# A change to a kernel

A Trainium2 kernel in Tile for eight cores. Each change is traced through the code before it is run; then its result is given, and at the end why.

## The inputs

From the reference program:

~~~python
kernel_name = 'mk_sandwich_d1_jaxref_r8_72153a'
~~~

The reference program's inputs, by name, type and shape, before any split over the cores:

~~~text
L0_attn_x: bfloat16 [2, 2048, 128]
L0_attn_wq: bfloat16 [128, 1024]
L0_attn_wk_down: bfloat16 [128, 64]
L0_attn_wv_down: bfloat16 [128, 64]
L0_attn_wk_up: bfloat16 [32, 128]
L0_attn_wv_up: bfloat16 [32, 128]
L0_attn_wo: bfloat16 [1024, 128]
L0_ffn_w1_w: bfloat16 [512, 128]
L0_ffn_w1_s: bfloat16 [512]
L0_ffn_w2_w: bfloat16 [512, 128]
L0_ffn_w2_s: bfloat16 [512]
L0_ffn_h1_w: bfloat16 [512, 512]
L0_ffn_h1_s: bfloat16 [512]
L0_ffn_h2_w: bfloat16 [512, 512]
L0_ffn_h2_s: bfloat16 [512]
L0_ffn_w3_w: bfloat16 [128, 512]
L0_ffn_w3_s: bfloat16 [128]
~~~

## The kernel

This version passes the check below.

~~~python
import numpy as np
import concourse.bass as bass
import concourse.tile as tile
from concourse import mybir
from concourse.libnrt import PhysicalAddress, get_dma_mask_from_physical, logical_to_physical_core_id
ACT = mybir.ActivationFunctionType
ALU = mybir.AluOpType
F32 = mybir.dt.float32
BF16 = mybir.dt.bfloat16
EPS = 1e-5
SCALE = 128.0 ** -0.5
def _mask(src, dst):
    return 0xFFFF if src == dst else get_dma_mask_from_physical(src, dst)
def _phys(arm, r):
    return logical_to_physical_core_id(arm.logical - arm.logical % 8 + r, arm.node_id_4)
def root_of(arm):
    dst = _phys(arm, 0)
    return PhysicalAddress.from_phys(dst, node_id=arm.node_id_4), _mask(_phys(arm, arm.logical % 8), dst)
def total_inc(arm):
    return sum(_mask(_phys(arm, r), _phys(arm, 0)).bit_count() for r in range(8))
def input_shard_spec():
    return {"L0_attn_x": ("core_a", None, None)}
def kernel(tc, ins, outs):
    nc = tc.nc
    V, S, G, PE = nc.vector, nc.scalar, nc.gpsimd, nc.tensor
    out = outs[0]
    x = ins["L0_attn_x"]
    import contextlib
    st = contextlib.ExitStack()
    with st:
        cp = st.enter_context(tc.sbuf_pool(name="const", bufs=1))
        wk = st.enter_context(tc.sbuf_pool(name="work", bufs=2))
        pp = st.enter_context(tc.sbuf_pool(name="probs", bufs=4))
        ps_stack = contextlib.ExitStack()
        ps_v = st.enter_context(tc.psum_pool(name="ps_v", bufs=1))
        ps_m = st.enter_context(tc.psum_pool(name="ps_m", bufs=3))
        ps_s = ps_stack.enter_context(tc.psum_pool(name="ps_s", bufs=2))
        def const(shape, dt, name):
            return cp.tile(shape, dt, name=name)
        def misc(shape, dt):
            return ps_m.tile(shape, dt, name="misc", tag="misc")
        x_sb = [const([128, 4, 128], BF16, f"x{j}") for j in range(4)]
        xv = x[0].rearrange("(j p c) d -> j p c d", j=4, p=128)
        wq_sb = const([128, 1024], BF16, "wq")
        wkd = const([128, 64], BF16, "wkd")
        wvd = const([128, 64], BF16, "wvd")
        wku = const([32, 128], BF16, "wku")
        wvu = const([32, 128], BF16, "wvu")
        wo_sb = const([128, 8, 128], BF16, "wo")
        nc.scalar.dma_start(out=wq_sb[:], in_=ins["L0_attn_wq"][:, :])
        nc.sync.dma_start(out=x_sb[0][:], in_=xv[0])
        nc.sync.dma_start(out=x_sb[1][:], in_=xv[1])
        nc.scalar.dma_start(out=wku[:], in_=ins["L0_attn_wk_up"][:, :])
        nc.sync.dma_start(out=wkd[:], in_=ins["L0_attn_wk_down"][:, :])
        nc.sync.dma_start(out=wvd[:], in_=ins["L0_attn_wv_down"][:, :])
        wn, sc = {}, {}
        for n in ("w1", "w2", "h1", "h2"):
            sc[n] = const([128, 4], BF16, f"{n}s")
            nc.sync.dma_start(out=sc[n][:], in_=ins[f"L0_ffn_{n}_s"].rearrange("(p t) -> p t", t=4))
        s3 = const([128, 1], BF16, "s3")
        nc.sync.dma_start(out=s3[:], in_=ins["L0_ffn_w3_s"].rearrange("(p t) -> p t", t=1))
        nc.sync.dma_start(out=x_sb[2][:], in_=xv[2])
        nc.sync.dma_start(out=x_sb[3][:], in_=xv[3])
        nc.sync.dma_start(out=wvu[:], in_=ins["L0_attn_wv_up"][:, :])
        nc.sync.dma_start(out=wo_sb[:], in_=ins["L0_attn_wo"].rearrange("(h e) d -> e h d", e=128))
        for n in ("w1", "w2", "h1", "h2"):
            src = ins[f"L0_ffn_{n}_w"]
            wn[n] = const([128, 4, src.shape[1]], BF16, f"{n}n")
            nc.sync.dma_start(out=wn[n][:], in_=src.rearrange("(p t) i -> p t i", t=4))
        w3n = const([128, 512], BF16, "w3n")
        nc.sync.dma_start(out=w3n[:], in_=ins["L0_ffn_w3_w"][:, :])
        order = tc.manual_schedule(engines={mybir.EngineType.PE, mybir.EngineType.Activation,
                                            mybir.EngineType.DVE, mybir.EngineType.Pool})
        order.__enter__()
        cpe = PE.snap(PE.partition_id() % 4, min_val=0, max_val=3)
        heat_ps = ps_v.tile([128, 512], F32, name="pv")
        def heat(k, n=512):
            for _ in range(k):
                PE.matmul(heat_ps[:, 0:n].rearrange("p (a q) -> p a q", q=128), lhsT=ident[:],
                          rhs=ident[:, None, :].to_broadcast([128, n // 128, 128]), start=True, stop=True)
        ident = const([128, 128], BF16, "ident")
        nhalf = const([128, 4], F32, "nhalf")
        epst = const([128, 1], F32, "epst")
        wk4 = const([128, 2, 2, 32], BF16, "wk4")
        wqk = const([128, 4, 2, 2, 32], BF16, "wqk")
        warm = const([128, 2], F32, "warm")
        KT = [const([128, 512], BF16, f"KT{j}") for j in range(4)]
        QT = [const([128, 4, 128], BF16, f"QT{j}") for j in range(4)]
        VL = [const([128, 4, 2, 33], BF16, f"VL{j}") for j in range(4)]
        dg = [[const([128, 2, 4, 128], BF16, f"dg{a}{t}") for t in range(4)] for a in range(2)]
        mask4 = const([128, 4, 32], BF16, "mask4")
        mask = const([128, 32], BF16, "mask")
        gat = const([128, 4, 8, 128], BF16, "gat")
        res = const([128, 4, 128], BF16, "res")
        V.memset(ident[:], 1.0)
        V.memset(epst[:], EPS)
        S.activation(warm[:, 0:1], epst[:], ACT.Sqrt)
        G.affine_select(out=ident[:], in_=ident[:], compare_op=ALU.is_equal, fill=0.0,
                        base=0, pattern=[[-1, 128]], channel_multiplier=1)
        V.memset(mask4[:], 1.0)
        V.memset(nhalf[:], -0.5)
        V.memset(wk4[:], 0.0)
        for t in range(1, 4):
            V.memset(dg[0][t][:, :, :, 0:32 * t], 0.0)
        cidx = V.snap(V.partition_id() % 4, min_val=0, max_val=3)
        def late_consts():
            G.memset(wqk[:].bitcast(F32), 0.0)
            for j in range(4):
                G.memset(VL[j][:, :, :, 32:33], 1.0)
            for cp_ in range(4):
                blk = mask4[32 * cp_:32 * cp_ + 32]
                G.affine_select(out=blk, in_=blk, compare_op=ALU.is_ge, fill=0.0,
                                base=-cp_, pattern=[[1, 4], [4, 32]], channel_multiplier=-4)
        def late_memsets():
            for t in range(1, 4):
                V.memset(dg[1][t][:, :, :, 0:32 * t], 0.0)
        def gat_memset(j):
            G.memset(gat[:, j].bitcast(F32), 0.0)
        wkuT = const([128, 32], BF16, "wkuT")
        wqT = const([128, 8, 128], BF16, "wqT")
        def wq_trans(hh):
            t = misc([128, 4, 128], BF16)
            for h in range(4):
                PE.transpose(t[:, h, :], wq_sb[:, (4 * hh + h) * 128:(4 * hh + h + 1) * 128], ident[:])
            S.copy(wqT[:, 4 * hh:4 * hh + 4, :], t[:])
        def wku_trans():
            t = misc([128, 512], BF16)
            PE.transpose(t[:, 0:32], wku[:], ident[0:32, 0:32])
            V.tensor_copy(wkuT[:], t[:, 0:32])
        def wqk_mm():
            t = misc([128, 2, 4, 32], F32)
            for h in range(8):
                PE.matmul(t[:, h // 4, h % 4, :], lhsT=wqT[:, h, :], rhs=wkuT[:], start=True, stop=True)
            S.copy(wqk[:, :, :, 0, :], t[:].rearrange("p g r l -> p r g l"))
        wvuT = const([128, 32], BF16, "wvuT")
        wvo = const([128, 2, 128], BF16, "wvo")
        def prep_wvo():
            t = misc([128, 512], BF16)
            PE.transpose(t[:, 0:32], wvu[:], ident[0:32, 0:32])
            V.tensor_copy(wvuT[:], t[:, 0:32])
            yield
            t = misc([128, 2, 128], F32)
            for h in range(8):
                g, r = h // 4, h % 4
                PE.matmul(t[32 * r:32 * r + 32, g, :], lhsT=wvuT[:], rhs=wo_sb[:, h, :], start=True, stop=True)
            m = wk.tile([128, 2], F32, name="wvom")
            V.tensor_reduce(m[:], t[:], axis=mybir.AxisListType.X, op=ALU.add)
            V.tensor_scalar(m[:], m[:], -1.0 / 128, None, op0=ALU.mult)
            for g in range(2):
                V.tensor_scalar(wvo[:, g, :], t[:, g, :], m[:, g:g + 1], None, op0=ALU.add)
            yield
        wT = {n: const([128, 4, 128], BF16, f"{n}T") for n in ("w1", "w2", "w3")}
        for n in ("h1", "h2"):
            wT[n] = const([128, 4, 4, 128], BF16, f"{n}T")
        def prep_ffn(n):
            if n == "w3":
                dgm = const([128, 128], BF16, "dg_w3")
                G.tensor_tensor(dgm[:], ident[:], s3[:].to_broadcast([128, 128]), op=ALU.mult)
                cen = const([128, 128], BF16, "cen_w3")
                G.memset(cen[:], -1.0 / 128)
                G.tensor_tensor(cen[:], cen[:], s3[:].to_broadcast([128, 128]), op=ALU.mult)
                yield
                t = misc([128, 4, 128], F32)
                wv = w3n[:].rearrange("d (p t) -> d t p", t=4)
                for ti in range(4):
                    PE.matmul(t[:, ti, :], lhsT=wv[:, ti, :], rhs=dgm[:], start=True, stop=False)
                    PE.matmul(t[:, ti, :], lhsT=wv[:, ti, :], rhs=cen[:], start=False, stop=True)
                V.tensor_copy(wT[n][:], t[:])
                yield
                return
            dgm = const([128, 4, 128], BF16, f"dg_{n}")
            if n == "w2":
                s = const([128, 4], BF16, "w2sh")
                G.tensor_scalar(s[:], sc[n][:], 0.5, None, op0=ALU.mult)
            else:
                s = sc[n]
            for t in range(4):
                G.tensor_tensor(dgm[:, t, :], ident[:], s[:, t:t + 1].to_broadcast([128, 128]), op=ALU.mult)
            yield
            if n in ("w1", "w2"):
                t = misc([128, 4, 128], F32)
                for to in range(4):
                    PE.matmul(t[:, to, :], lhsT=wn[n][:, to, :], rhs=dgm[:, to, :], start=True, stop=True)
                V.tensor_copy(wT[n][:], t[:])
                yield
            else:
                for ti in range(4):
                    t = misc([128, 4, 128], F32)
                    for to in range(4):
                        wv = wn[n][:, to, :].rearrange("o (p t) -> o t p", t=4)
                        PE.matmul(t[:, to, :], lhsT=wv[:, ti, :], rhs=dgm[:, to, :], start=True, stop=True)
                    V.tensor_copy(wT[n][:, ti], t[:])
                    yield
        def rstd_of(var_ap, n, nm):
            r = wk.tile([128, n], F32, name=f"r_{nm}")
            e = wk.tile([128, n], F32, name=f"e_{nm}")
            V.tensor_scalar(e[:], var_ap, EPS, None, op0=ALU.add)
            G.tensor_tensor(r[:], e[:], nhalf[:, 0:n], op=ALU.pow)
            return r
        st0 = [const([128, 4, 6], F32, f"stt{j}") for j in range(4)]
        mv0 = [const([128, 4, 2], F32, f"mv0{j}") for j in range(4)]
        r0 = [const([128, 4], F32, f"r0{j}") for j in range(4)]
        xns = [const([128, 4, 128], BF16, f"xn{j}") for j in range(4)]
        xnTs = [const([128, 4, 4, 32], BF16, f"xnT{j}") for j in range(4)]
        def bn(j, cs):
            for c in cs:
                V.bn_stats(st0[j][:, c, :], x_sb[j][:, c, :])
        def aggr(j):
            for c in range(4):
                V.bn_aggr(mv0[j][:, c, :], st0[j][:, c, :])
        def sqrt_rstd(j):
            S.activation(r0[j][:], mv0[j][:, :, 1], ACT.Sqrt, bias=epst[:, 0:1])
        def norm(j):
            for c in range(4):
                V.tensor_scalar(xns[j][:, c, :], x_sb[j][:, c, :], mv0[j][:, c, 0:1], r0[j][:, c:c + 1],
                                op0=ALU.subtract, op1=ALU.mult)
        def trans(j):
            tp = misc([128, 4, 128], BF16)
            for c in range(4):
                PE.transpose(tp[:, c, :], xns[j][:, c, :], ident[:])
            V.tensor_copy(xnTs[j][:], tp[:].rearrange("d c (t p) -> d t c p", t=4))
        def kproj(j):
            kp = misc([128, 512], F32)
            PE.matmul(kp[:], lhsT=wk4[:].rearrange("p a b l -> p (a b l)"),
                      rhs=xnTs[j][:].rearrange("d t c p -> d (t c p)"), start=True, stop=True)
            return kp
        def qproj(j, split=False):
            qp = misc([128, 4, 128], F32)
            qb = misc([128, 4, 128], F32) if split else qp
            for r_ in range(4):
                PE.matmul((qp if r_ < 2 else qb)[:, r_, :].rearrange("p (t i) -> p t i", t=4),
                          lhsT=wqk[:, r_].rearrange("p a b l -> p (a b l)"),
                          rhs=xnTs[j][:, :, bass.ds(cpe, 1), :].rearrange("d t o p -> d t (o p)"),
                          start=True, stop=True)
            if split:
                S.copy(QT[j][:, 2:4], qb[:, 2:4])
                V.tensor_copy(QT[j][:, 0:2], qp[:, 0:2])
            else:
                V.tensor_copy(QT[j][:], qp[:])
        def vproj(j):
            vp = misc([128, 4, 2, 32], F32)
            for t in range(4):
                PE.matmul(vp[:, t].rearrange("k g l -> k (g l)"), lhsT=xnTs[j][:, t].rearrange("d c p -> d (c p)"),
                          rhs=wvd[:], start=True, stop=True)
            V.tensor_copy(VL[j][:, :, :, 0:32], vp[:])
        def kfull(j):
            kp = kproj(j)
            V.tensor_copy(KT[j][:], kp[:])
        def stats0(j):
            bn(j, range(4))
            aggr(j)
            e = wk.tile([128, 4], F32, name="e_ln0")
            V.tensor_scalar(e[:], mv0[j][:, :, 1], EPS, None, op0=ALU.add)
            G.tensor_tensor(r0[j][:], e[:], nhalf[:], op=ALU.pow)
        x2s = [const([128, 128], F32, f"x2_{j}") for j in range(4)]
        xfT = [const([128, 128], BF16, f"xfT{j}") for j in range(4)]
        def stats(src, nm):
            s6 = wk.tile([128, 6], F32, name="s6")
            mv = wk.tile([128, 2], F32, name=f"mv{nm}")
            V.bn_stats(s6[:], src)
            V.bn_aggr(mv[:], s6[:])
            return mv, rstd_of(mv[:, 1:2], 1, nm)
        def post(j):
            on = ons[j]
            tp = misc([128, 2, 128], BF16)
            for g in range(2):
                PE.transpose(tp[:, g, :], on[:, 4 * g:4 * g + 4, :].rearrange("q r l -> q (r l)"), ident[:])
            onT = wk.tile([128, 2, 128], BF16, name="onT")
            V.tensor_copy(onT[:], tp[:])
            yield
            yield
            ap_ = misc([128, 128], F32)
            for g in range(2):
                PE.matmul(ap_[:], lhsT=onT[:, g, :], rhs=wvo[:, g, :], start=(g == 0), stop=(g == 1))
            _, r = stats(ap_[:], "ln1")
            yield
            yield
            V.scalar_tensor_tensor(x2s[j][:], ap_[:], r[:, 0:1],
                                   x_sb[j][:, bass.ds(cidx, 1), :].rearrange("p o d -> p (o d)"),
                                   op0=ALU.mult, op1=ALU.add)
            mv, r = stats(x2s[j][:], "ln2")
            yield
            yield
            xf = wk.tile([128, 128], BF16, name="xf")
            V.tensor_scalar(xf[:], x2s[j][:], mv[:, 0:1], r[:, 0:1], op0=ALU.subtract, op1=ALU.mult)
            yield
            yield
            tp = misc([128, 128], BF16)
            PE.transpose(tp[:], xf[:], ident[:])
            V.tensor_copy(xfT[j][:], tp[:])
            yield
        hA = [const([128, 4, 128], BF16, f"hA{j}") for j in range(4)]
        def ffn1(j):
            pa = misc([128, 4, 128], F32)
            for t in range(4):
                PE.matmul(pa[:, t, :], lhsT=wT["w1"][:, t, :], rhs=xfT[j][:], start=True, stop=True)
            yield
            pb = misc([128, 4, 128], F32)
            for t in range(4):
                PE.matmul(pb[:, t, :], lhsT=wT["w2"][:, t, :], rhs=xfT[j][:], start=True, stop=True)
            th = wk.tile([128, 4, 128], F32, name="th")
            S.activation(th[:], pa[:], ACT.Tanh, scale=0.5)
            u = wk.tile([128, 4, 128], F32, name="u")
            V.scalar_tensor_tensor(u[:], th[:], 1.0, pa[:], op0=ALU.add, op1=ALU.mult)
            V.tensor_tensor(hA[j][:], u[:], pb[:], op=ALU.mult)
            yield
        tail_pool = []
        def big():
            return tail_pool[0].tile([128, 4, 128], F32, name="big")
        hG = {}
        def hid_mm(n, j, src, ph):
            for to in range(4):
                for ti in range(4):
                    PE.matmul(ph[:, to, :], lhsT=wT[n][:, ti, to, :], rhs=src[:, ti, :],
                              start=(ti == 0), stop=(ti == 3))
        def hid_gelu(n, j, ph):
            hG[n, j] = wk.tile([128, 4, 128], BF16, name=f"g{n}")
            S.activation(hG[n, j][:], ph[:], ACT.Gelu)
        def out_mm(j):
            pf = misc([128, 128], F32)
            for ti in range(4):
                PE.matmul(pf[:], lhsT=hG["h2", j][:, ti, :], rhs=wT["w3"][:, ti, :], start=(ti == 0), stop=(ti == 3))
            return pf
        def out_stats(pf):
            return stats(pf[:], "ln3")[1]
        def out_res(j, pf, r):
            V.scalar_tensor_tensor(res[:, j, :], pf[:], r[:, 0:1], x2s[j][:], op0=ALU.mult, op1=ALU.add)
        def hid_split(n, src):
            pa, pb = big(), big()
            ph = [pa[:, 0, :], pa[:, 1, :], pb[:, 0, :], pb[:, 1, :]]
            def mm(to, ti):
                PE.matmul(ph[to], lhsT=wT[n][:, ti, to, :], rhs=src[:, ti, :],
                          start=(ti == 0 and to % 2 == 0), stop=(ti == 3), skip_group_check=True)
            for ti in range(2):
                for to in range(4):
                    mm(to, ti)
            for to in range(4):
                for ti in range(2, 4):
                    mm(to, ti)
            g = const([128, 4, 128], BF16, f"last{n}")
            S.activation(g[:, 0:2], pa[:, 0:2], ACT.Gelu)
            S.activation(g[:, 2:4], pb[:, 0:2], ACT.Gelu)
            return g
        steps = []
        for j in range(4):
            dt = [(j, j, t, True) for t in range(4)]
            ot = [(j, k, t, False) for k in range(j) for t in range(4)]
            seq = ot[:4] + [e for p in zip(dt, ot[4:8]) for e in p] + ot[8:] if j > 1 else ot + dt
            steps += [(*e, i == 0, i == len(seq) - 1) for i, e in enumerate(seq)]
        N = len(steps)
        sps, Ps, pvs, ons = {}, {}, {}, {}
        def emit_s(n):
            j, jk, t, diag, first, last = steps[n]
            q0 = 32 * t if diag else 0
            w = 4 * (128 - q0)
            sps[n] = ps_s.tile([128, 2, 512], F32, name="sps")
            for g in range(2):
                PE.matmul(sps[n][:, g, 0:w], lhsT=KT[jk][64 * g:64 * g + 64, t * 128:(t + 1) * 128],
                          rhs=QT[j][64 * g:64 * g + 64, :, q0:128], start=True, stop=True)
        def emit_exp(n):
            j, jk, t, diag, first, last = steps[n]
            q0 = 32 * t if diag else 0
            w = 4 * (128 - q0)
            P = dg[j % 2][t] if diag else pp.tile([128, 2, 4, 128], BF16, name="P")
            Ps[n] = P
            S.activation(P[:, :, :, q0:128], sps[n][:, :, 0:w].rearrange("k g (r q) -> k g r q", r=4),
                         ACT.Exp, scale=SCALE)
            if diag:
                pm = P[:, :, :, q0:q0 + 32].rearrange("k g r q -> k (g r) q")
                G.tensor_tensor(pm, pm, mask[:, None, :].to_broadcast([128, 8, 32]), op=ALU.mult)
        def emit_pv(n):
            j, jk, t, diag, first, last = steps[n]
            if first:
                pvs[j] = ps_v.tile([128, 512], F32, name="pv")
            pvt = pvs[j]
            pv = pvt[:, 0:264].rearrange("p (h e) -> p h e", h=8)
            for h in range(8):
                g, r = h // 4, h % 4
                PE.matmul(pv[:, h, :], lhsT=Ps[n][:, g, r, :], rhs=VL[jk][:, t, g, :],
                          start=(first and h == 0), stop=last, skip_group_check=True)
            PE.matmul(pvt[:, 264:392], lhsT=ident[:], rhs=ident[:], start=False, stop=True, skip_group_check=True)
            if last:
                rc = wk.tile([128, 8], F32, name="rc")
                V.reciprocal(rc[:], pv[:, :, 32])
                on = const([128, 8, 32], BF16, f"on{j}")
                V.tensor_tensor(on[:], pv[:, :, 0:32], rc[:, :, None].to_broadcast([128, 8, 32]), op=ALU.mult)
                ons[j] = on
        def run(g):
            for _ in g:
                pass
        def chain(*gs):
            for g in gs:
                yield from g
        def call(f, *a):
            f(*a)
            yield
        def blanks(k):
            for _ in range(k):
                yield
        def U(f, *a):
            return lambda: f(*a)
        def dve_rstd(j):
            e = wk.tile([128, 4], F32, name="e_ln0")
            V.tensor_scalar(e[:], mv0[j][:, :, 1], EPS, None, op0=ALU.add)
            G.tensor_tensor(r0[j][:], e[:], nhalf[:], op=ALU.pow)
        wvo_g = prep_wvo()
        wg = {n: prep_ffn(n) for n in ("w1", "w2", "h1", "h2", "w3")}
        late_consts()
        heat(6)
        bn(0, range(4))
        aggr(0)
        sqrt_rstd(0)
        wq_trans(0)
        bn(1, [0])
        V.reciprocal(r0[0][:], r0[0][:])
        V.tensor_copy(wk4[:, :, 0, :], wkd[:].rearrange("p (g l) -> p g l", g=2))
        next(wg["w1"])
        wq_trans(1)
        wku_trans()
        norm(0)
        heat(1)
        wqk_mm()
        S.activation(warm[:, 1:2], epst[:], ACT.Exp)
        bn(1, [1, 2])
        trans(0)
        heat(1)
        bn(1, [3])
        aggr(1)
        dve_rstd(1)
        kp = kproj(0)
        V.tensor_copy(KT[0][:, 0:256], kp[:, 0:256])
        qproj(0, True)
        S.copy(KT[0][:, 256:512], kp[:, 256:512])
        next(wg["w2"])
        heat(1)
        emit_s(0)
        emit_s(1)
        vproj(0)
        V.tensor_copy(mask[:], mask4[:, bass.ds(cidx, 1), :].rearrange("p o q -> p (o q)"))
        norm(1)
        heat(2)
        trans(1)
        heat(1)
        W = lambda n: U(next, wg[n])
        post_g, ffn_g = {}, {}
        units = {n: [] for n in range(48)}
        def at(n, *fs):
            units[n] += fs
        def chain_at(g, start, gaps):
            n = start
            for gp in gaps:
                at(n, U(next, g))
                n += gp
        at(1, U(qproj, 1, True))
        at(2, U(kfull, 1))
        at(3, U(vproj, 1), U(stats0, 2))
        at(4, U(next, wvo_g), U(late_memsets))
        at(5, U(norm, 2))
        at(6, U(next, wvo_g), W("h1"))
        at(7, U(trans, 2))
        at(8, U(stats0, 3))
        at(9, U(qproj, 2))
        at(10, U(kfull, 2))
        at(11, U(vproj, 2), U(norm, 3))
        at(12, W("w1"), W("h2"))
        at(13, W("w2"))
        at(14, U(trans, 3))
        at(16, U(qproj, 3))
        at(17, U(kfull, 3))
        at(18, U(vproj, 3))
        for i, n in enumerate((19, 20, 21, 22)):
            at(n, W("h1"))
            at(n + 7, W("h2"))
        at(24, W("w3"))
        at(31, W("w3"))
        for i in range(4):
            at(25 + i, U(gat_memset, i))
        pending = []
        lat = {}
        for n in range(N):
            emit_exp(n)
            if n + 2 < N:
                emit_s(n + 2)
            while pending and n >= pending[0] + (2 if steps[pending[0]][3] else 1):
                m = pending.pop(0)
                emit_pv(m)
                if steps[m][5]:
                    j = steps[m][0]
                    lat[j] = chain(blanks(1), post(j), ffn1(j))
            pending.append(n)
            for j in list(lat):
                if next(lat[j], "end") == "end":
                    del lat[j]
            for f in units[n]:
                f()
        while lat:
            for j in list(lat):
                if next(lat[j], "end") == "end":
                    del lat[j]
        ph = {}
        for j in range(2):
            ph[j] = misc([128, 4, 128], F32)
            hid_mm("h1", j, hA[j], ph[j])
        for m in pending:
            emit_pv(m)
        ps_stack.close()
        with tc.collective(replica_groups=[list(range(8))], shared_outs=[gat[:]], sems=4) as cc:
            tail_pool.append(st.enter_context(tc.psum_pool(name="ps_t", bufs=4)))
            p3 = post(3)
            hid_gelu("h1", 0, ph[0])
            hid_gelu("h1", 1, ph[1])
            ph[2] = big()
            hid_mm("h1", 2, hA[2], ph[2])
            next(p3)
            hid_gelu("h1", 2, ph[2])
            for i in range(2):
                next(p3)
            q = {}
            for j in range(2):
                q[j] = big()
                hid_mm("h2", j, hG["h1", j], q[j])
                hid_gelu("h2", j, q[j])
            pf, r3 = {}, {}
            for i in range(2):
                next(p3)
            pf[0] = out_mm(0)
            for i in range(2):
                next(p3)
            r3[0] = out_stats(pf[0])
            run(p3)
            pa = big()
            for t in range(4):
                PE.matmul(pa[:, t, :], lhsT=wT["w1"][:, t, :], rhs=xfT[3][:], start=True, stop=True)
            pb = big()
            for t in range(4):
                PE.matmul(pb[:, t, :], lhsT=wT["w2"][:, t, :], rhs=xfT[3][:], start=True, stop=True)
            th = wk.tile([128, 4, 128], F32, name="th")
            u = wk.tile([128, 4, 128], F32, name="u")
            for i in range(2):
                hs = slice(2 * i, 2 * i + 2)
                S.activation(th[:, hs], pa[:, hs], ACT.Tanh, scale=0.5)
            for i in range(2):
                hs = slice(2 * i, 2 * i + 2)
                V.scalar_tensor_tensor(u[:, hs], th[:, hs], 1.0, pa[:, hs], op0=ALU.add, op1=ALU.mult)
                V.tensor_tensor(hA[3][:, hs], u[:, hs], pb[:, hs], op=ALU.mult)
            out_res(0, pf[0], r3[0])
            q[2] = big()
            hid_mm("h2", 2, hG["h1", 2], q[2])
            hid_gelu("h2", 2, q[2])
            pf[1] = out_mm(1)
            r3[1] = out_stats(pf[1])
            g1 = hid_split("h1", hA[3])
            pf[2] = out_mm(2)
            out_res(1, pf[1], r3[1])
            r3[2] = out_stats(pf[2])
            hG["h2", 3] = hid_split("h2", g1)
            out_res(2, pf[2], r3[2])
            pf[3] = out_mm(3)
            r3[3] = out_stats(pf[3])
            out_res(3, pf[3], r3[3])
            order.__exit__(None, None, None)
            for j in range(4):
                for arm in tc.SwitchCoreId([mybir.EngineType.Pool]):
                    rank = arm.logical % 8
                    root, emask = root_of(arm)
                    cc.remote_dma(gat[:, j, rank, :], res[:, j, :], remote_sem=cc.sems[j],
                                  pid=root.pnc, routing_id=root.rid, dma_engine_mask=emask)
                    if rank == 0:
                        cc.wait_inc(cc.sems[j], total_inc(arm), acquire=[gat[:, j]])
            for j in range(4):
                nc.sync.dma_start(
                    out=out.rearrange("b (j i c) d -> j i b (c d)", j=4, i=128)[j],
                    in_=gat[:, j].rearrange("i (b c) d -> i b (c d)", b=2))
~~~

## The check

Each version is built for the chip and then run in the instruction-level simulator with its race detector on. The run must end, and the outputs must be finite and agree with the reference within bounds. A version can fail by a data race, a semaphore race, a deadlock, NaN or inf, wrong values, a read of memory that it has not written, or a refusal by the build. The simulator fills memory that was never written with NaN and refuses most reads of bytes that still belong to an earlier tile. Tile gives a tile its slot at its first write; tiles of one tag take their slots in the order in which the code first writes them, while other ready work may be reordered; a deadlock over slots is found when the kernel is built.

## Change 1, to the kernel above

~~~diff
--- before.py
+++ after.py
@@ -30,7 +30,7 @@
     with st:
         cp = st.enter_context(tc.sbuf_pool(name="const", bufs=1))
         wk = st.enter_context(tc.sbuf_pool(name="work", bufs=2))
-        pp = st.enter_context(tc.sbuf_pool(name="probs", bufs=4))
+        pp = st.enter_context(tc.sbuf_pool(name="probs", bufs=6))
         ps_stack = contextlib.ExitStack()
         ps_v = st.enter_context(tc.psum_pool(name="ps_v", bufs=1))
         ps_m = st.enter_context(tc.psum_pool(name="ps_m", bufs=3))
@@ -113,7 +113,7 @@
                                 base=-cp_, pattern=[[1, 4], [4, 32]], channel_multiplier=-4)
         def late_memsets():
             for t in range(1, 4):
-                V.memset(dg[1][t][:, :, :, 0:32 * t], 0.0)
+                G.memset(dg[1][t][:].bitcast(F32)[:, :, :, 0:16 * t], 0.0)
         def gat_memset(j):
             G.memset(gat[:, j].bitcast(F32), 0.0)
         wkuT = const([128, 32], BF16, "wkuT")
@@ -137,12 +137,14 @@
         def prep_wvo():
             t = misc([128, 512], BF16)
             PE.transpose(t[:, 0:32], wvu[:], ident[0:32, 0:32])
+            yield
             V.tensor_copy(wvuT[:], t[:, 0:32])
             yield
             t = misc([128, 2, 128], F32)
             for h in range(8):
                 g, r = h // 4, h % 4
                 PE.matmul(t[32 * r:32 * r + 32, g, :], lhsT=wvuT[:], rhs=wo_sb[:, h, :], start=True, stop=True)
+            yield
             m = wk.tile([128, 2], F32, name="wvom")
             V.tensor_reduce(m[:], t[:], axis=mybir.AxisListType.X, op=ALU.add)
             V.tensor_scalar(m[:], m[:], -1.0 / 128, None, op0=ALU.mult)
@@ -152,35 +154,36 @@
         wT = {n: const([128, 4, 128], BF16, f"{n}T") for n in ("w1", "w2", "w3")}
         for n in ("h1", "h2"):
             wT[n] = const([128, 4, 4, 128], BF16, f"{n}T")
+        dgw = {n: const([128, 4, 128], BF16, f"dg_{n}") for n in ("w1", "w2", "h1", "h2")}
+        dgw["w3"] = const([128, 128], BF16, "dg_w3")
+        cen = const([128, 128], BF16, "cen_w3")
+        w2sh = const([128, 4], BF16, "w2sh")
+        def diag(n, ts=range(4)):
+            if n == "w3":
+                G.tensor_tensor(dgw[n][:], ident[:], s3[:].to_broadcast([128, 128]), op=ALU.mult)
+                G.memset(cen[:], -1.0 / 128)
+                G.tensor_tensor(cen[:], cen[:], s3[:].to_broadcast([128, 128]), op=ALU.mult)
+                return
+            if n == "w2" and 0 in ts:
+                G.tensor_scalar(w2sh[:], sc[n][:], 0.5, None, op0=ALU.mult)
+            sv = w2sh if n == "w2" else sc[n]
+            for t in ts:
+                G.tensor_tensor(dgw[n][:, t, :], ident[:], sv[:, t:t + 1].to_broadcast([128, 128]), op=ALU.mult)
         def prep_ffn(n):
             if n == "w3":
-                dgm = const([128, 128], BF16, "dg_w3")
-                G.tensor_tensor(dgm[:], ident[:], s3[:].to_broadcast([128, 128]), op=ALU.mult)
-                cen = const([128, 128], BF16, "cen_w3")
-                G.memset(cen[:], -1.0 / 128)
-                G.tensor_tensor(cen[:], cen[:], s3[:].to_broadcast([128, 128]), op=ALU.mult)
-                yield
                 t = misc([128, 4, 128], F32)
                 wv = w3n[:].rearrange("d (p t) -> d t p", t=4)
                 for ti in range(4):
-                    PE.matmul(t[:, ti, :], lhsT=wv[:, ti, :], rhs=dgm[:], start=True, stop=False)
+                    PE.matmul(t[:, ti, :], lhsT=wv[:, ti, :], rhs=dgw[n][:], start=True, stop=False)
                     PE.matmul(t[:, ti, :], lhsT=wv[:, ti, :], rhs=cen[:], start=False, stop=True)
+                yield
                 V.tensor_copy(wT[n][:], t[:])
                 yield
-                return
-            dgm = const([128, 4, 128], BF16, f"dg_{n}")
-            if n == "w2":
-                s = const([128, 4], BF16, "w2sh")
-                G.tensor_scalar(s[:], sc[n][:], 0.5, None, op0=ALU.mult)
-            else:
-                s = sc[n]
-            for t in range(4):
-                G.tensor_tensor(dgm[:, t, :], ident[:], s[:, t:t + 1].to_broadcast([128, 128]), op=ALU.mult)
-            yield
-            if n in ("w1", "w2"):
+            elif n in ("w1", "w2"):
                 t = misc([128, 4, 128], F32)
                 for to in range(4):
-                    PE.matmul(t[:, to, :], lhsT=wn[n][:, to, :], rhs=dgm[:, to, :], start=True, stop=True)
+                    PE.matmul(t[:, to, :], lhsT=wn[n][:, to, :], rhs=dgw[n][:, to, :], start=True, stop=True)
+                yield
                 V.tensor_copy(wT[n][:], t[:])
                 yield
             else:
@@ -188,9 +191,10 @@
                     t = misc([128, 4, 128], F32)
                     for to in range(4):
                         wv = wn[n][:, to, :].rearrange("o (p t) -> o t p", t=4)
-                        PE.matmul(t[:, to, :], lhsT=wv[:, ti, :], rhs=dgm[:, to, :], start=True, stop=True)
+                        PE.matmul(t[:, to, :], lhsT=wv[:, ti, :], rhs=dgw[n][:, to, :], start=True, stop=True)
+                    yield
                     V.tensor_copy(wT[n][:, ti], t[:])
-                    yield
+                yield
         def rstd_of(var_ap, n, nm):
             r = wk.tile([128, n], F32, name=f"r_{nm}")
             e = wk.tile([128, n], F32, name=f"e_{nm}")
@@ -218,6 +222,8 @@
             tp = misc([128, 4, 128], BF16)
             for c in range(4):
                 PE.transpose(tp[:, c, :], xns[j][:, c, :], ident[:])
+            return tp
+        def put_xnT(j, tp):
             V.tensor_copy(xnTs[j][:], tp[:].rearrange("d c (t p) -> d t c p", t=4))
         def kproj(j):
             kp = misc([128, 512], F32)
@@ -232,7 +238,9 @@
                           lhsT=wqk[:, r_].rearrange("p a b l -> p (a b l)"),
                           rhs=xnTs[j][:, :, bass.ds(cpe, 1), :].rearrange("d t o p -> d t (o p)"),
                           start=True, stop=True)
-            if split:
+            return qp, qb
+        def put_qt(j, qp, qb):
+            if qp is not qb:
                 S.copy(QT[j][:, 2:4], qb[:, 2:4])
                 V.tensor_copy(QT[j][:, 0:2], qp[:, 0:2])
             else:
@@ -242,16 +250,36 @@
             for t in range(4):
                 PE.matmul(vp[:, t].rearrange("k g l -> k (g l)"), lhsT=xnTs[j][:, t].rearrange("d c p -> d (c p)"),
                           rhs=wvd[:], start=True, stop=True)
+            return vp
+        def put_vl(j, vp):
             V.tensor_copy(VL[j][:, :, :, 0:32], vp[:])
-        def kfull(j):
-            kp = kproj(j)
-            V.tensor_copy(KT[j][:], kp[:])
-        def stats0(j):
-            bn(j, range(4))
-            aggr(j)
+        def pool_rstd(j):
             e = wk.tile([128, 4], F32, name="e_ln0")
             V.tensor_scalar(e[:], mv0[j][:, :, 1], EPS, None, op0=ALU.add)
             G.tensor_tensor(r0[j][:], e[:], nhalf[:], op=ALU.pow)
+        def chunk_stats(j):
+            bn(j, range(4))
+            yield
+            aggr(j)
+            pool_rstd(j)
+            yield
+            yield
+            norm(j)
+        def chunk_proj(j):
+            tp = trans(j)
+            yield
+            put_xnT(j, tp)
+            yield
+            qq = qproj(j)
+            yield
+            put_qt(j, *qq)
+            kp = kproj(j)
+            yield
+            V.tensor_copy(KT[j][:], kp[:])
+            vp = vproj(j)
+            yield
+            put_vl(j, vp)
+            yield
         x2s = [const([128, 128], F32, f"x2_{j}") for j in range(4)]
         xfT = [const([128, 128], BF16, f"xfT{j}") for j in range(4)]
         def stats(src, nm):
@@ -265,28 +293,27 @@
             tp = misc([128, 2, 128], BF16)
             for g in range(2):
                 PE.transpose(tp[:, g, :], on[:, 4 * g:4 * g + 4, :].rearrange("q r l -> q (r l)"), ident[:])
+            yield
             onT = wk.tile([128, 2, 128], BF16, name="onT")
             V.tensor_copy(onT[:], tp[:])
-            yield
             yield
             ap_ = misc([128, 128], F32)
             for g in range(2):
                 PE.matmul(ap_[:], lhsT=onT[:, g, :], rhs=wvo[:, g, :], start=(g == 0), stop=(g == 1))
+            yield
             _, r = stats(ap_[:], "ln1")
-            yield
             yield
             V.scalar_tensor_tensor(x2s[j][:], ap_[:], r[:, 0:1],
                                    x_sb[j][:, bass.ds(cidx, 1), :].rearrange("p o d -> p (o d)"),
                                    op0=ALU.mult, op1=ALU.add)
             mv, r = stats(x2s[j][:], "ln2")
             yield
-            yield
             xf = wk.tile([128, 128], BF16, name="xf")
             V.tensor_scalar(xf[:], x2s[j][:], mv[:, 0:1], r[:, 0:1], op0=ALU.subtract, op1=ALU.mult)
             yield
-            yield
             tp = misc([128, 128], BF16)
             PE.transpose(tp[:], xf[:], ident[:])
+            yield
             V.tensor_copy(xfT[j][:], tp[:])
             yield
         hA = [const([128, 4, 128], BF16, f"hA{j}") for j in range(4)]
@@ -300,6 +327,7 @@
                 PE.matmul(pb[:, t, :], lhsT=wT["w2"][:, t, :], rhs=xfT[j][:], start=True, stop=True)
             th = wk.tile([128, 4, 128], F32, name="th")
             S.activation(th[:], pa[:], ACT.Tanh, scale=0.5)
+            yield
             u = wk.tile([128, 4, 128], F32, name="u")
             V.scalar_tensor_tensor(u[:], th[:], 1.0, pa[:], op0=ALU.add, op1=ALU.mult)
             V.tensor_tensor(hA[j][:], u[:], pb[:], op=ALU.mult)
@@ -399,14 +427,9 @@
                 yield
         def U(f, *a):
             return lambda: f(*a)
-        def dve_rstd(j):
-            e = wk.tile([128, 4], F32, name="e_ln0")
-            V.tensor_scalar(e[:], mv0[j][:, :, 1], EPS, None, op0=ALU.add)
-            G.tensor_tensor(r0[j][:], e[:], nhalf[:], op=ALU.pow)
-        wvo_g = prep_wvo()
-        wg = {n: prep_ffn(n) for n in ("w1", "w2", "h1", "h2", "w3")}
         late_consts()
-        heat(6)
+        late_memsets()
+        heat(2)
         bn(0, range(4))
         aggr(0)
         sqrt_rstd(0)
@@ -414,85 +437,78 @@
         bn(1, [0])
         V.reciprocal(r0[0][:], r0[0][:])
         V.tensor_copy(wk4[:, :, 0, :], wkd[:].rearrange("p (g l) -> p g l", g=2))
-        next(wg["w1"])
+        diag("w1")
         wq_trans(1)
         wku_trans()
         norm(0)
-        heat(1)
+        heat(1, 256)
         wqk_mm()
         S.activation(warm[:, 1:2], epst[:], ACT.Exp)
         bn(1, [1, 2])
-        trans(0)
-        heat(1)
+        tp = trans(0)
+        put_xnT(0, tp)
+        heat(1, 256)
         bn(1, [3])
+        kp = kproj(0)
         aggr(1)
-        dve_rstd(1)
-        kp = kproj(0)
         V.tensor_copy(KT[0][:, 0:256], kp[:, 0:256])
-        qproj(0, True)
+        qq = qproj(0, True)
+        put_qt(0, *qq)
         S.copy(KT[0][:, 256:512], kp[:, 256:512])
-        next(wg["w2"])
-        heat(1)
+        pool_rstd(1)
         emit_s(0)
         emit_s(1)
-        vproj(0)
+        vp = vproj(0)
+        put_vl(0, vp)
+        norm(1)
         V.tensor_copy(mask[:], mask4[:, bass.ds(cidx, 1), :].rearrange("p o q -> p (o q)"))
-        norm(1)
-        heat(2)
-        trans(1)
         heat(1)
-        W = lambda n: U(next, wg[n])
-        post_g, ffn_g = {}, {}
-        units = {n: [] for n in range(48)}
-        def at(n, *fs):
-            units[n] += fs
-        def chain_at(g, start, gaps):
-            n = start
-            for gp in gaps:
-                at(n, U(next, g))
-                n += gp
-        at(1, U(qproj, 1, True))
-        at(2, U(kfull, 1))
-        at(3, U(vproj, 1), U(stats0, 2))
-        at(4, U(next, wvo_g), U(late_memsets))
-        at(5, U(norm, 2))
-        at(6, U(next, wvo_g), W("h1"))
-        at(7, U(trans, 2))
-        at(8, U(stats0, 3))
-        at(9, U(qproj, 2))
-        at(10, U(kfull, 2))
-        at(11, U(vproj, 2), U(norm, 3))
-        at(12, W("w1"), W("h2"))
-        at(13, W("w2"))
-        at(14, U(trans, 3))
-        at(16, U(qproj, 3))
-        at(17, U(kfull, 3))
-        at(18, U(vproj, 3))
-        for i, n in enumerate((19, 20, 21, 22)):
-            at(n, W("h1"))
-            at(n + 7, W("h2"))
-        at(24, W("w3"))
-        at(31, W("w3"))
-        for i in range(4):
-            at(25 + i, U(gat_memset, i))
+        tp = trans(1)
+        put_xnT(1, tp)
+        heat(1)
+        def first_proj():
+            qq = qproj(1, True)
+            yield
+            put_qt(1, *qq)
+            kp = kproj(1)
+            yield
+            V.tensor_copy(KT[1][:], kp[:])
+            vp = vproj(1)
+            yield
+            put_vl(1, vp)
+        start = {n: [] for n in range(N)}
+        start[0] += [first_proj()]
+        start[1] += [chunk_stats(2)]
+        start[4] += [prep_wvo(), call(diag, "w2")]
+        start[5] += [chunk_proj(2), call(diag, "h1", range(2))]
+        start[6] += [call(diag, "h1", range(2, 4))]
+        start[8] += [chunk_stats(3)]
+        start[9] += [prep_ffn("w1")]
+        start[11] += [prep_ffn("w2")]
+        start[12] += [chunk_proj(3), call(diag, "h2", range(2))]
+        start[13] += [call(diag, "h2", range(2, 4))]
+        start[18] += [prep_ffn("h1")]
+        start[20] += [call(diag, "w3")]
+        start[25] += [prep_ffn("h2")]
+        start[31] += [prep_ffn("w3")]
+        for j in range(4):
+            start[24 + j] += [call(gat_memset, j)]
         pending = []
-        lat = {}
+        active = []
         for n in range(N):
             emit_exp(n)
             if n + 2 < N:
                 emit_s(n + 2)
-            while pending and n >= pending[0] + (2 if steps[pending[0]][3] else 1):
+            while pending and n >= pending[0] + (2 if steps[pending[0]][3] or steps[pending[0]][4] else 1):
                 m = pending.pop(0)
                 emit_pv(m)
                 if steps[m][5]:
                     j = steps[m][0]
-                    lat[j] = chain(blanks(1), post(j), ffn1(j))
+                    active.insert(0, chain(blanks(1), post(j), ffn1(j)))
             pending.append(n)
-            for j in list(lat):
-                if next(lat[j], "end") == "end":
-                    del lat[j]
-            for f in units[n]:
-                f()
+            active += start[n]
+            active = [g for g in active if next(g, "end") != "end"]
+        lat = dict(enumerate(active))
         while lat:
             for j in list(lat):
                 if next(lat[j], "end") == "end":
@@ -513,19 +529,18 @@
             hid_mm("h1", 2, hA[2], ph[2])
             next(p3)
             hid_gelu("h1", 2, ph[2])
-            for i in range(2):
-                next(p3)
+            next(p3)
+            next(p3)
+            next(p3)
             q = {}
             for j in range(2):
                 q[j] = big()
                 hid_mm("h2", j, hG["h1", j], q[j])
                 hid_gelu("h2", j, q[j])
             pf, r3 = {}, {}
-            for i in range(2):
-                next(p3)
+            next(p3)
             pf[0] = out_mm(0)
-            for i in range(2):
-                next(p3)
+            next(p3)
             r3[0] = out_stats(pf[0])
             run(p3)
             pa = big()
~~~

### Trace

1. The hunks in order.
- `probs` goes from 4 to 6 slots.
- `late_memsets` moves to Pool through an fp32 view.
- `prep_wvo`, `prep_ffn`, `post` and `ffn1` get their yields between the PE writes and the DVE reads of a `misc` tile.
- The diagonal builds become `diag`, writing the new names `dgw`, `cen` and `w2sh`.
- `trans`, `qproj` and `vproj` now return their PSUM tile, which `put_xnT`, `put_qt` and `put_vl` read later.
- `chunk_stats`, `chunk_proj` and `first_proj` replace the units.
- The prologue is reordered with fewer `heat` calls.
- The loop uses `start` and `active`, and the `emit_pv` delay also becomes 2 for a first step.
- The tail spreads `next(p3)` differently.

2. Space. `P` is 2·4·128·2 = 2048 bytes a partition, so two more slots add 4 KiB. `dgw`, `cen` and `w2sh` existed before as consts inside `prep_ffn`. The listed consts are far from the roughly 208 KiB limit. PSUM stays 1 + 3 + 2·2 = 8 banks.

3. Is the new Pool memset legal, and does it hit the right bytes? `dg[1][t][:].bitcast(F32)[:, :, :, 0:16 * t]` views 128 bf16 as 64 fp32, so 16t words are 32t bf16, the same bytes as before. The target is SBUF, which Pool may write. `emit_exp` writes `q0:128` with `q0 = 32 * t`, a disjoint range. The first reader of `dg[1]` is `emit_pv(8)`, and the memset is now emitted before the loop.

4. Steps by hand: j=0 is 0–3, j=1 is 4–11, j=2 is 12–23, j=3 is 24–39, so N = 40. The `start` keys reach 31 and fit.
- `emit_pv` of steps 0–3 falls at n=2–5; step 4 is `first`, so 4 and 5 both go at n=6.
- Step 11 goes at n=13, step 23 at n=24, step 38 at n=39, and 39 after the loop.
- The posts are therefore inserted at n=5, 13 and 24. `ps_v` has one slot: `pvs[1]` is first written at n=6, after `rc` and `on` were emitted at n=5.

5. Are the attention operands written before they are read?
- `first_proj`: n=0 qproj, n=1 `put_qt(1)` and kproj, n=2 KT[1] and vproj, n=3 VL[1]. `emit_s(4)` comes at n=2 and `emit_s(8)` at n=6.
- `chunk_stats(2)` runs n=1–4 with `norm` at 4. `chunk_proj(2)`: trans at 5, QT at 8, KT at 9, VL at 10. `emit_s(12)` is at n=10, `emit_s(16)` at n=14, `emit_pv(16)` at n=18.
- `chunk_stats(3)` ends with `norm` at 11. `chunk_proj(3)`: trans 12, QT 15, KT 16, VL 17. `emit_s(24)` is at n=22.
Every write precedes its read.

6. Are the weights ready? `wvo` is written at n=7, and post 0 reaches `rhs=wvo[:, g, :]` at n=8 (blank 5, tp 6, onT 7, ap_ 8). That is one step of margin in emission order.
`diag("w1")` is in the prologue and w2's at n=4. The copies of w1T and w2T are at n=10 and n=12, against ffn1 of post 0 at n=14 and n=15. h1 diagonals are at n=5 and 6, its matmuls from 18 and last copy at 22; h2 diagonals at 12 and 13, matmuls from 25, last copy at 29; w3 diagonal at 20, matmuls at 31, copy at 32. The hidden matmuls of h1 follow the loop.

7. Can the three `misc` slots deadlock, now that tiles stay live across steps? PE takes its work in emitted order, so the question is whether a PE first write can wait for a read that itself depends on later PE work.
- n=0: qp and qb, both read at n=1 before kp is written.
- n=6: the chunk 2 transpose, post 0's tp and the `wvo` t fill the three slots; `put_xnT` frees one in the same step, before any fourth.
- n=9: post 0's ap_ (held until x2 at n=10), vp of chunk 2 and w1's t. kp was read earlier in the step, so three are live.
- n=14: tp of post 1, pa of post 0, qp of chunk 3.
- n=15: onT frees tp, pb takes it; `put_qt` frees qp and kp takes it. Live: pa, pb, kp.

8. At n=16 the list is post 1, post 0, chunk 3. Post 1 first emits `ap_ = misc(...)` and its matmuls, a fourth tile while pa, pb and kp are all still unread. This PE write must wait.
What frees a slot? Post 0 emits `V.scalar_tensor_tensor(u[:], th[:], 1.0, pa[:], ...)` and the `hA` product in the same step. They need pa, pb (PE at n=14 and 15) and `th` (ACT at n=15). ACT reaches tanh after exp(15), whose scores were emitted at n=13. DVE's work before `u` is onT and `put_qt` at n=15, on PE results of n=14.
None of this waits on PE after the blocked matmul, so DVE frees pa and pb and PE goes on. A stall, then, with no cycle; the order is kept per engine.

9. Later trips: n=20 post 1's tp and h1's t; n=23 pa and pb only; n=27 ap_ and one h2 tile; n=31 tp and w3's t; n=33–35 pa and pb. At most three. `active` is empty after n=39, so `lat` is empty.

10. Other pools. `wk` tiles with two slots: `th` and `u` of posts 0 and 1 lie at n=15–16 and 23–24, and `r_ln1` at 9–10 and 17–18. At most three `P` tiles are live (24, 25, 26 at n=26). `sps` keeps `emit_s(n + 2)` after `emit_exp(n)`.

11. Prologue. kp, qp and qb are three live tiles, read by `put_qt` and the two KT copies before `vproj` asks for a slot. `norm(1)` waits for the Pool `pow`, emitted earlier behind the memsets and `diag("w1")`, which need only DMAs and `ident`. `mask` is copied before `emit_exp(0)`. `heat(1, 256)` views two blocks of 128, which fits.

12. Tail. `post` now has yields after tp, onT, ap_, ln1 stats, x2 with ln2 stats, xf, tp, xfT: eight. One `next`, three, one, one, then `run(p3)` finish it before `xfT[3]` is read. pf[0], ap_ and tp fit, since ap_'s last read precedes `out_mm(0)`.

13. Names. `diag` is a local in the `emit_*` functions and does not hide the outer function in `start`. No call to `stats0`, `kfull`, `dve_rstd`, `W` or `at` remains.

14. PSUM bank sharing. The Trainium skill's PSUM page warns that two engines on one bank and quadrant collide. Each moved reader depends on the tile its matmuls wrote, so Tile orders it, and live tiles have their own banks. The accumulate flags are unchanged inside each tile.

15. Weighing up. No fault was found. The riskiest new access is post 1's ap_ at n=16 with all slots taken; post 0's `V.scalar_tensor_tensor(u[:], th[:], 1.0, pa[:], ...)` in the same step closes it, as it needs nothing later on PE. The forecast is a pass, with the leftover risk in how the builder treats that stall.

Verdict before the run: it passes the check (chance of passing: 86 in 100).

### Result

The version passed the check.

## Why change 1 passed

A near version read memory that it had not written, or went out of bounds:

~~~text
concourse.bass_interp.WorkerFailure: Worker process crashed during simulation: 1 (exit code 1), 2 (exit code 1), 3 (exit code 1), 4 (exit code 1), 5 (exit code 1), 6 (exit code 1), 7 (exit code 1), 8 (exit code 1)
Worker 1 raised RuntimeError: Attempt to read data for sbuf tensor QT1_168 (id: 37) accessed memory that's uninitialized
(The other workers' errors are in this exception's `raised`, and on stderr.)
~~~

From that version to this one:

~~~diff
--- before.py
+++ after.py
@@ -478,5 +478,6 @@
             put_vl(1, vp)
         start = {n: [] for n in range(N)}
-        start[1] += [first_proj(), chunk_stats(2)]
+        start[0] += [first_proj()]
+        start[1] += [chunk_stats(2)]
         start[4] += [prep_wvo(), call(diag, "w2")]
         start[5] += [chunk_proj(2), call(diag, "h1", range(2))]
~~~

The spot where the near version failed is QT[1]. At n=2 the loop runs `emit_s(n + 2)`, that is `emit_s(4)`, before it advances the generators in `active`. Step 4 is `(1, 0, 0, False)`: its matmuls read `KT[0]` and `QT[j]` with j=1.

With `start[0] += [first_proj()]`, `qproj(1, True)` is emitted at n=0 and `put_qt(1, *qq)` at n=1. Both halves of QT[1] are therefore written before the code reaches `emit_s(4)`, and Tile orders the read behind those writes.

The near version put `first_proj()` in `start[1]`. There qproj fell at n=1 and `put_qt` at n=2, after `emit_s(4)` of the same trip. No write of QT[1] had yet been emitted, so there was nothing for the read to depend on; the message names `QT1_168` as uninitialized. That diff only moves this generator one trip earlier.

The rule comes from the loop's code and the message: a read is ordered only behind writes that the code has already emitted. KT[1] and VL[1] have more room: KT[1] is copied at n=2 against `emit_s(8)` at n=6, and VL[1] at n=3 against `emit_pv(8)` at n=10.

On a chip. No chip run of this version is shown, and a pass in the simulator leaves that open.

The trace in hindsight. The forecast was right. Step 5 decided it: "n=0 qproj, n=1 `put_qt(1)`" against `emit_s(4)` at n=2, exactly the margin that the near version loses. Step 15 ranked the `misc` stall at n=16 above it.

Step 3 is false in "The first reader of `dg[1]` is `emit_pv(8)`": the Pool multiply on `pm` in `emit_exp(8)` reads `dg[1][0]` first, and the bytes of the memset are first read by `emit_pv(9)`. Step 8 is inexact in "pa, pb and kp are all still unread": the tanh emitted at n=15 already reads pa, and what still holds its slot is the second read, by `u` at n=16. The conclusion about the stall is unchanged.

The pass settles the doubt left in step 15: the build found no cycle over the three `misc` slots.

To carry over. When work inside a software-pipelined loop is regrouped into generators, set the trip that emits each operand's write against the trip that emits its first read, including look-ahead such as `emit_s(n + 2)` and the order of calls within one trip.
